# A change to a kernel

A Trainium2 kernel in raw Bass. Each change is traced through the code before it is run; then its result is given, and at the end why.

## The inputs

From the reference program:

~~~python
kernel_name = 'mk_dlrm_tower_d1_rec_r8_34af9f'
~~~

The reference program's inputs, by name, type and shape:

~~~text
dense_ctx: float32 [512, 16]
ids: int32 [512, 24]
tbl_0: float32 [125000, 16]
tbl_1: float32 [1000, 16]
tbl_2: float32 [125000, 16]
tbl_3: float32 [1000, 16]
tbl_4: float32 [125000, 16]
tbl_5: float32 [1000, 16]
tbl_6: float32 [12500, 16]
tbl_7: float32 [1000, 16]
tbl_8: float32 [1250, 16]
tbl_9: float32 [125000, 16]
tbl_10: float32 [1000, 16]
tbl_11: float32 [1000, 16]
tbl_12: float32 [12500, 16]
tbl_13: float32 [1250, 16]
tbl_14: float32 [1000, 16]
tbl_15: float32 [1000, 16]
tbl_16: float32 [1250, 16]
tbl_17: float32 [1000, 16]
tbl_18: float32 [125000, 16]
tbl_19: float32 [12500, 16]
tbl_20: float32 [125000, 16]
tbl_21: float32 [1000, 16]
tbl_22: float32 [1250, 16]
tbl_23: float32 [125000, 16]
W_top1: float32 [208, 512]
b_top1: float32 [512]
W_top2: float32 [512, 256]
b_top2: float32 [256]
W_top3: float32 [256, 1]
L0_rec_W0: float32 [576, 64]
L0_rec_W1: float32 [1536, 64]
L0_rec_W2: float32 [1536, 64]
~~~

## The kernel

This version passes the check below.

~~~python
import concourse.bass as bass
from concourse import mybir
from contextlib import ExitStack
import numpy as np
F32 = mybir.dt.float32
BF16 = mybir.dt.bfloat16
I32 = mybir.dt.int32
ALU = mybir.AluOpType
ACT = mybir.ActivationFunctionType
AX = mybir.AxisListType
B, F, D, H = 512, 24, 16, 64
PARTS = 3
UNIT_B = 64
UNITS = B // UNIT_B
GB = 8
GROUPS = UNIT_B // GB
CG = GROUPS // 2
CHUNK = CG * GB * D
POS = 2 * CHUNK
FH = F // 2
TS = 2
DMA_STEPS = ((2,4),(4,7),(7,12))
PAIRS = F * (F + 1) // 2
PT = 3
PR = PAIRS // PT
W0K = 6
W0R = F * F // W0K
GF = (FH + 1) * GB
RING = 6
PAD_AT = 9
FIRST_LATE = 2
D_CTX, N1, N2 = 16, 512, 256
M1, M2 = N1 // 128, N2 // 128
C_PAIR, C_SPREAD = 0, PAIRS
C_JOIN = C_SPREAD + TS * 128
C_EYE = C_JOIN + F
C_SEL = C_EYE + 64
C_F32 = 128 + GB
BATCHES = ((0, 6), (6, 2))
def dlrm_tower(nc, a, out):
    ctx = ExitStack()
    with ctx:
        def sb(name, shape, dt=F32):
            return ctx.enter_context(nc.sbuf_tensor(name, shape, dt))
        def ps(name, cols=512):
            return ctx.enter_context(nc.psum_tensor(name, [128, cols], F32))
        def sem(name):
            return ctx.enter_context(nc.semaphore(name))
        lookup = sb("lookup_sb", [128, (UNITS + 1) * FH], I32)
        rows = sb("rows", [128, UNITS, FH], I32)
        sel_f32 = sb("sel_f32", [128, C_SEL])
        sel = sb("sel", [128, C_SEL], BF16)
        cf = sb("cf", [128, C_F32])
        fold = sb("fold", [W0R, W0K, PAIRS])
        w0 = sb("w0", [W0R, W0K, H])
        w0p = sb("w0p", [PR, PT, H])
        w1 = sb("w1", [128, FH, H])
        w2 = sb("w2", [128, FH, H])
        wt1a = sb("wt1a", [128, N1])
        wt1b = sb("wt1b", [H + D_CTX, N1])
        wt2 = sb("wt2", [128, M1, N2])
        wt3 = sb("wt3", [128, M2])
        b1 = sb("b1", [128, M1])
        b2 = sb("b2", [128, M2])
        emb = sb("emb", [128, 2, FH * D])
        rest = sb("rest", [128, FH * D])
        xs = sb("xs", [128, D, 64], BF16)
        xt = sb("xt", [128, 2, POS], BF16)
        xf = sb("xf", [F, POS])
        xf_dram = nc.dram_tensor("xf_dram", (2, F, POS), F32, kind="Internal").ap()
        xspread = sb("xspread", [128, FH - TS, POS])
        xdiag = sb("xdiag", [128, 2, GROUPS, F + 1, GB])
        sq = sb("sq", [PR, PT, 2, CHUNK])
        x1 = sb("x1", [128, 2, POS])
        prod = sb("prod", [128, RING, POS])
        x2 = sb("x2", [128, CHUNK])
        x2t = sb("x2t", [128, CG, 128])
        gram = sb("gram", [128, UNITS * FH * UNIT_B])
        z12 = sb("z12", [128, B])
        z3d = sb("z3d", [H + D_CTX, B])
        h1 = sb("h1", [128, M1, B])
        h2 = sb("h2", [128, M2, B])
        y = sb("y", [1, B])
        spread_ps = [ps(f"spread{i}", POS) for i in range(2)]
        x2_ps, x1_ps, pair_ps, misc = ps("x2_ps"), ps("x1_ps"), ps("pair_ps"), ps("misc")
        misc_bf = misc[:, :].bitcast(BF16)
        ids_in, rows_done, sel_in, sel_done, cf_in = (sem(n) for n in (
            "ids_in", "rows_done", "sel_in", "sel_done", "cf_in"))
        w0_in, w1_in, w2_in, top_in, pad_done, ones_done = (sem(n) for n in (
            "w0_in", "w1_in", "w2_in", "top_in", "pad_done", "ones_done"))
        gathered = [sem("gathered_even"), sem("gathered_odd")]
        split_step, split_done = sem("split_step"), sem("split_done")
        w0p_mm, w0p_done = sem("w0p_mm"), sem("w0p_done")
        xt_mm, xt_done = sem("xt_mm"), sem("xt_done")
        xf_mm, xf_done, xf_stored = sem("xf_mm"), sem("xf_done"), sem("xf_stored")
        spread_in = [sem(f"spread_in{i}") for i in range(len(DMA_STEPS))]
        join_mm, xdiag_done = sem("join_mm"), sem("xdiag_done")
        pair_mm, sq_done = sem("pair_mm"), sem("sq_done")
        x1_mm, x1_done, z1_done = sem("x1_mm"), sem("x1_done"), sem("z1_done")
        spread_mm, prod_done, x2_mm, x2_done = sem("spread_mm"), sem("prod_done"), sem("x2_mm"), sem("x2_done")
        x2t_mm, x2t_done = sem("x2t_mm"), sem("x2t_done")
        gram_mm, gram_done = sem("gram_mm"), sem("gram_done")
        z3_mm, z3_half, z3_done, h1_mm, h1_done = sem("z3_mm"), sem("z3_half"), sem("z3_done"), sem("h1_mm"), sem("h1_done")
        h2_mm, h2_done, y_mm, y_done, stored = (sem(n) for n in ("h2_mm", "h2_done", "y_mm", "y_done", "stored"))
        eye_f = cf[:, 0:128]
        block_mask = cf[:, 128:128 + GB]
        spread_halves = [s[:, CHUNK * c:CHUNK * (c + 1)] for s in spread_ps for c in range(2)]
        pair_banks = [pair_ps[:, :]] + [spread_halves[i] for i in (2, 3, 0, 1, 2)]
        first_pairs = [pair_ps[:, :], x2_ps[:, :]] + spread_halves
        h2_banks = (spread_halves[0:M2], (pair_ps, x1_ps))
        y_banks = (spread_halves[2], misc)
        block = ctx.enter_context(nc.Block())
        def all_units(engine, unit):
            unit(0, 0, True, False)
            with engine.Fori(0, (UNITS - 2) // 2) as i:
                for s in range(2):
                    unit(2 * i + 1 + s, 1 - s, False, False)
            unit(UNITS - 1, 1, False, True)
        @block.sync
        def _(sp):
            sp.dma_start(lookup[:, :], a["lookup"][:, :]).then_inc(ids_in, 16)
            sp.dma_start(fold[:, :, :], a["const_fold"].rearrange("(k p) n -> p k n", p=W0R)).then_inc(w0_in, 16)
            sp.dma_start(w0[:, :, :], a["L0_rec_W0"].rearrange("(k p) o -> p k o", p=W0R)).then_inc(w0_in, 16)
            sp.dma_start(cf[:, :], a["const_f32"][:, :]).then_inc(cf_in, 16)
            for w, name, got in ((w1, "L0_rec_W1", w1_in), (w2, "L0_rec_W2", w2_in)):
                by_step = a[name].rearrange("(q t h) o -> q h t o", q=2, t=FH)
                for q in range(2):
                    sp.dma_start(w[H * q:H * q + H, :, :], by_step[q]).then_inc(got, 16)
            def spread(v, half, is_first):
                sp.wait_ge(xf_done, 2 * v + 2)
                sp.dma_start(xf_dram[half], xf[:, :]).then_inc(xf_stored, 16)
                sp.wait_ge(xf_stored, 16 * v + 16)
                for got, (t0, t1) in zip(spread_in, DMA_STEPS):
                    if not is_first:
                        sp.wait_ge(prod_done, FH * v - (FH - t1))
                    for q in range(2):
                        src = xf_dram[half, FH * q + t0:FH * q + t1, :]
                        sp.dma_start(xspread[H * q:H * q + H, t0 - TS:t1 - TS, :],
                                     src.unsqueeze(0).broadcast_to([H, t1 - t0, POS])).then_inc(got, 16)
            def unit(u, half, is_first, is_last):
                if not is_last:
                    spread(u + 1, 1 - half, False)
            spread(0, 0, True)
            all_units(sp, unit)
            sp.wait_ge(y_done, len(BATCHES))
            sp.dma_start(out.rearrange("b o -> o b"), y[:, :]).then_inc(stored, 16)
            sp.wait_ge(stored, 16)
        @block.gpsimd
        def _(pool):
            pool.wait_ge(ids_in, 16)
            by_unit = lookup[:, :].rearrange("p (u f) -> p u f", f=FH)
            nc.gpsimd.tensor_tensor(rows[:, :, :], by_unit[:, 0:UNITS, :],
                                    by_unit[:, UNITS:, :].broadcast_to([128, UNITS, FH]),
                                    ALU.add).then_inc(rows_done, 1)
            pool.wait_ge(rows_done, 1)
            for u in range(UNITS):
                if u >= 2:
                    pool.wait_ge(split_done, u - 1)
                for f in range(FH):
                    if u == 0 and f == PAD_AT:
                        nc.gpsimd.memset(xs[:, :, PARTS * FH:], 0.0).then_inc(pad_done, 1)
                    nc.gpsimd.indirect_dma_start(
                        out=emb[:, u % 2, D * f:D * (f + 1)], out_offset=None, in_=a["tables"][:, :],
                        in_offset=bass.IndirectOffsetOnAxis(ap=rows[:, u, f:f + 1], axis=0),
                    ).then_inc(gathered[u % 2], 16)
        @block.tensor
        def _(pe):
            def spread(t, half):
                for c in range(2):
                    last = nc.tensor.matmul(spread_ps[t % 2][:, CHUNK * c:CHUNK * (c + 1)],
                                            sel[:, C_SPREAD + 128 * t:C_SPREAD + 128 * (t + 1)],
                                            xt[:, half, CHUNK * c:CHUNK * (c + 1)], start=True, stop=True)
                last.then_inc(spread_mm, 1)
            def back(w, half, t, beside_front):
                if t == 2:
                    pe.wait_ge(x2_done, w + 1)
                    if beside_front:
                        pe.wait_ge(xf_done, 2 * w + 6)
                    for g in range(CG):
                        last = nc.tensor.transpose(misc[:, 128 * g:128 * (g + 1)], x2[:, 128 * g:128 * (g + 1)], eye_f)
                    last.then_inc(x2t_mm, 1)
                if t == 4:
                    pe.wait_ge(x2t_done, w + 1)
                    if beside_front:
                        pe.wait_ge(sq_done, 6 * w + 14)
                    for c, sums in enumerate((misc, pair_ps)):
                        for g in range(CG):
                            for q in range(2):
                                last = nc.tensor.matmul(
                                    sums[H * q:H * q + H, GF * g:GF * g + (FH + q) * GB], x2t[:, g, H * c:H * c + H],
                                    xdiag[:, half, CG * c + g, FH * q:FH * q + FH + q, :].rearrange("p f b -> p (f b)"),
                                    start=True, stop=True)
                        last.then_inc(gram_mm, 1)
            def join(v, half, behind):
                pe.wait_ge(xf_done, 2 * v + 2)
                if behind:
                    pe.wait_ge(gram_done, 2 * v - 2)
                for g in range(GROUPS):
                    last = nc.tensor.matmul(misc[:, F * g:F * (g + 1)], xt[:, half, 128 * g:128 * (g + 1)],
                                            sel[:, C_JOIN:C_JOIN + F], start=True, stop=True)
                last.then_inc(join_mm, 1)
            def front(v, half, t, is_first, behind):
                if t == 0:
                    for d in range(D):
                        for q in range(2):
                            last = nc.tensor.transpose(misc_bf[64 * q:64 * q + 64, UNIT_B * d:UNIT_B * (d + 1)],
                                                       xs[64 * q:64 * q + 64, d, :],
                                                       sel[64 * q:64 * q + 64, C_EYE:C_EYE + 64])
                    last.then_inc(xt_mm, 1)
                if t == 1:
                    pe.wait_ge(xt_done, v + 1)
                    for c in range(2):
                        last = nc.tensor.matmul(misc[64 * c:64 * c + F, :], sel[:, C_JOIN:C_JOIN + F],
                                                xt[:, half, CHUNK * c:CHUNK * (c + 1)], start=True, stop=True)
                    last.then_inc(xf_mm, 1)
                for i in {1: (0,), 2: (1,), 3: (2, 3), 4: (4, 5)}.get(t, ()):
                    if i == 5 and not is_first:
                        pe.wait_ge(sq_done, 6 * v + 2)
                    k, c = i // 2, i % 2
                    nc.tensor.matmul((first_pairs if is_first else pair_banks)[i][0:PR, :],
                                     sel[:, C_PAIR + PR * k:C_PAIR + PR * (k + 1)],
                                     xt[:, half, CHUNK * c:CHUNK * (c + 1)], start=True, stop=True).then_inc(pair_mm, 1)
                if t == 3 and is_first:
                    join(v, half, behind)
                if t in (3, 5, 6):
                    k = (3, 5, 6).index(t)
                    pe.wait_ge(sq_done, 6 * v + 2 * k + 2)
                    if k == 0 and not is_first:
                        pe.wait_ge(x1_done, 4 * v)
                    for c in range(2):
                        last = nc.tensor.matmul(x1_ps[H * c:H * c + H, :], w0p[:, k, :], sq[:, k, c, :],
                                                start=(k == 0), stop=(k == PT - 1))
                    if k == PT - 1:
                        last.then_inc(x1_mm, 1)
                if t == 6 and not is_first:
                    join(v, half, behind)
            g_all = gram[:, :].rearrange("p (u f b) -> p f u b", f=FH, b=UNIT_B)
            def mlp(n, step):
                u0, un = BATCHES[n]
                cols = slice(UNIT_B * u0, UNIT_B * (u0 + un))
                width = UNIT_B * un
                hidden = [bank[:, 0:width] for bank in spread_halves]
                if step == 0:
                    pe.wait_ge(gram_done, 2 * (u0 + un))
                    pe.wait_ge(x1_done, 4 * UNITS)
                    for t in range(0, FH, 2):
                        for s in range(2):
                            last = nc.tensor.matmul(x1_ps[H * s:H * s + H, 0:width], w2[:, t + s, :],
                                                    g_all[:, t + s, u0:u0 + un, :], start=(t == 0), stop=(t == FH - 2))
                    last.then_inc(z3_mm, 1)
                if step == 1:
                    pe.wait_ge(z1_done, u0 + un)
                    if n == 1:
                        pe.wait_ge(y_done, 1)
                    for m in range(M1):
                        nc.tensor.matmul(hidden[m], wt1a[:, 128 * m:128 * (m + 1)], z12[:, cols], start=True, stop=False)
                if step == 2:
                    pe.wait_ge(z3_done, n + 1)
                    for m in range(M1):
                        nc.tensor.matmul(hidden[m], wt1b[:, 128 * m:128 * (m + 1)], z3d[:, cols], start=False,
                                         stop=True).then_inc(h1_mm, 1)
                if 3 <= step < 3 + M1:
                    k = step - 3
                    pe.wait_ge(h1_done, M1 * n + (max(k + 1, M2) if n == 0 else k + 1))
                    for m in range(M2):
                        last = nc.tensor.matmul(h2_banks[n][m][:, 0:width], wt2[:, k, 128 * m:128 * (m + 1)],
                                                h1[:, k, cols], start=(k == 0), stop=(k == M1 - 1))
                        if k == M1 - 1:
                            last.then_inc(h2_mm, 1)
                if step == 3 + M1:
                    for k in range(M2):
                        pe.wait_ge(h2_done, M2 * n + k + 1)
                        last = nc.tensor.matmul(y_banks[n][0:1, 0:width], wt3[:, k:k + 1], h2[:, k, cols],
                                                start=(k == 0), stop=(k == M2 - 1))
                    last.then_inc(y_mm, 1)
            def unit(u, half, is_first, is_last):
                late = FIRST_LATE if is_first else 0
                for t in range(FH):
                    if t == late and not is_last:
                        pe.wait_ge(split_done, u + 2)
                        pe.wait_ge(xdiag_done, u + 1)
                        if is_first:
                            front(u + 1, 1 - half, 0, False, False)
                    pe.wait_ge(prod_done, FH * u + t + 1)
                    if t == 0:
                        spread(TS - 1, half)
                    if t >= FH - (TS - 1) and not is_last:
                        spread(t - (FH - (TS - 1)), 1 - half)
                    if t == late and not is_last and not is_first:
                        front(u + 1, 1 - half, 0, False, True)
                    if t == 0 and not is_first:
                        pe.wait_ge(x2_done, u)
                    for c in range(2):
                        last = nc.tensor.matmul(x2_ps[H * c:H * c + H, :], w1[:, t, :],
                                                prod[:, t % RING, CHUNK * c:CHUNK * (c + 1)],
                                                start=(t == 0), stop=(t == FH - 1))
                    last.then_inc(x2_mm, 1)
                    if t > late and not is_last:
                        front(u + 1, 1 - half, t - late, False, not is_first)
                    if not is_first:
                        back(u - 1, 1 - half, t, not is_last)
                    if is_last:
                        for step in MLP_STEPS.get(t, ()):
                            mlp(0, step)
            pe.wait_ge(pad_done, 1)
            pe.wait_ge(w0_in, 32)
            for k in range(PT):
                for r in range(W0K):
                    last = nc.tensor.matmul(misc[0:PR, H * k:H * (k + 1)], fold[:, r, PR * k:PR * (k + 1)], w0[:, r, :],
                                            start=(r == 0), stop=(r == W0K - 1))
            last.then_inc(w0p_mm, 1)
            pe.wait_ge(sel_done, 1)
            pe.wait_ge(cf_in, 16)
            pe.wait_ge(ones_done, 2)
            pe.wait_ge(w0p_done, 1)
            pe.wait_ge(split_done, 1)
            for t in range(7):
                front(0, 0, t, True, False)
            pe.wait_ge(w1_in, 32)
            for t in range(TS - 1):
                spread(t, 0)
            pe.wait_ge(w2_in, 32)
            pe.wait_ge(top_in, 16 * 7)
            all_units(pe, unit)
            mlp(0, 5)
            back(UNITS - 1, (UNITS - 1) % 2, 2, False)
            mlp(0, 6)
            back(UNITS - 1, (UNITS - 1) % 2, 4, False)
            mlp(0, 7)
            for step in range(4 + M1):
                mlp(1, step)
        @block.scalar
        def _(act):
            act.dma_start(sel_f32[:, :], a["const_sel"][:, :]).then_inc(sel_in, 16)
            for dst, src in ((wt1a[:, :], a["W_top1"][0:128, :]), (wt1b[:, :], a["W_top1"][128:, :]),
                             (wt2[:, :, :], a["W_top2"].rearrange("(k p) n -> p k n", p=128)), (wt3[:, :], a["W_top3"][:, :]),
                             (b1[:, :], a["b_top1"][:, :]), (b2[:, :], a["b_top2"][:, :]), (z3d[H:, :], a["dense_t"][:, :])):
                act.dma_start(dst, src).then_inc(top_in, 16)
            def copy(o, i):
                return nc.scalar.activation(o, i, ACT.Copy)
            def x2_copy(w):
                act.wait_ge(x2_mm, FH * (w + 1))
                copy(x2[:, :], x2_ps[:, :]).then_inc(x2_done, 1)
            def back(w, t):
                if t == 2:
                    act.wait_ge(x2t_mm, w + 1)
                    copy(x2t[:, :, :].rearrange("p g m -> p (g m)"), misc[:, :]).then_inc(x2t_done, 1)
                if t == 4:
                    for c, bank in enumerate((misc, pair_ps)):
                        act.wait_ge(gram_mm, 2 * w + c + 1)
                        sums = bank[:, 0:CG * GF].rearrange("p (g f b) -> p g f b", g=CG, b=GB)
                        here = gram[:, bass.ds(w * (FH * UNIT_B), FH * UNIT_B)]
                        here = here.rearrange("p (f c g b) -> p c g f b", f=FH, c=2, g=CG)
                        copy(here[:, c], sums[:, :, 0:FH, :])
                        zs = z12[H:2 * H, bass.ds(w * UNIT_B + c * CG * GB, CG * GB)]
                        copy(zs.rearrange("p (g b) -> p g b", g=CG), sums[H:2 * H, :, FH, :]).then_inc(gram_done, 1)
            def front(v, half, t, is_first):
                if t == 0:
                    act.wait_ge(xt_mm, v + 1)
                    copy(xt[:, half, :].rearrange("p (g d b) -> p g d b", g=GROUPS, d=D),
                         misc_bf.rearrange("p (d g b) -> p g d b", d=D, g=GROUPS)).then_inc(xt_done, 1)
                if t == 1 and not is_first:
                    act.wait_ge(xf_stored, 16 * v)
                    act.wait_ge(xf_mm, v + 1)
                    for c in range(2):
                        copy(xf[:, CHUNK * c:CHUNK * (c + 1)], misc[64 * c:64 * c + F, :]).then_inc(xf_done, 1)
                for i in {1: (0,), 2: (1,), 3: (2, 3), 4: (4, 5)}.get(t, ()):
                    if i == 0 and not is_first:
                        act.wait_ge(x1_mm, v)
                    act.wait_ge(pair_mm, 6 * v + i + 1)
                    nc.scalar.activation(sq[:, i // 2, i % 2, :], (first_pairs if is_first else pair_banks)[i][0:PR, :],
                                         ACT.Square).then_inc(sq_done, 1)
                if t == 6:
                    act.wait_ge(x1_mm, v + 1)
                    for c in range(1 if is_first else 2):
                        for q in range(2):
                            copy(x1[H * q:H * q + H, half, CHUNK * c:CHUNK * (c + 1)],
                                 x1_ps[H * c:H * c + H, :]).then_inc(x1_done, 1)
            def mlp(n, step):
                u0, un = BATCHES[n]
                cols = slice(UNIT_B * u0, UNIT_B * (u0 + un))
                width = UNIT_B * un
                if step == 0:
                    act.wait_ge(z3_mm, n + 1)
                    copy(z3d[0:H, cols], x1_ps[H:2 * H, 0:width]).then_inc(z3_half, 1)
                if step == 2:
                    for m in range(M1):
                        act.wait_ge(h1_mm, M1 * n + m + 1)
                        nc.scalar.activation(h1[:, m, cols], spread_halves[m][:, 0:width], ACT.Relu, bias=b1[:, m:m + 1]).then_inc(h1_done, 1)
                if step == 2 + M1:
                    for m in range(M2):
                        act.wait_ge(h2_mm, M2 * n + m + 1)
                        nc.scalar.activation(h2[:, m, cols], h2_banks[n][m][:, 0:width], ACT.Relu,
                                             bias=b2[:, m:m + 1]).then_inc(h2_done, 1)
                if step == 3 + M1:
                    act.wait_ge(y_mm, n + 1)
                    copy(y[:, cols], y_banks[n][0:1, 0:width]).then_inc(y_done, 1)
            def unit(u, half, is_first, is_last):
                late = FIRST_LATE if is_first else 0
                if not is_first:
                    x2_copy(u - 1)
                for t in range(FH):
                    if t >= late and not is_last:
                        front(u + 1, 1 - half, t - late, False)
                    if not is_first:
                        back(u - 1, t)
                    if is_last:
                        for step in MLP_STEPS.get(t, ()):
                            mlp(0, step)
            act.wait_ge(w0p_mm, 1)
            copy(w0p[:, :, :].rearrange("p k o -> p (k o)"), misc[0:PR, 0:PT * H]).then_inc(w0p_done, 1)
            for t in range(7):
                front(0, 0, t, True)
            act.wait_ge(top_in, 16 * 7)
            all_units(act, unit)
            x2_copy(UNITS - 1)
            back(UNITS - 1, 2)
            mlp(0, 6)
            back(UNITS - 1, 4)
            mlp(0, 7)
            for step in range(4 + M1):
                mlp(1, step)
        @block.vector
        def _(dve):
            def split(v, half, step):
                parts = xs[:, :, 0:PARTS * FH].rearrange("p d (s f) -> p s f d", s=PARTS)
                x = emb[:, half, :].rearrange("p (f d) -> p f d", d=D)
                r = rest[:, :].rearrange("p (f d) -> p f d", d=D)
                if step == 0:
                    dve.wait_ge(gathered[half], 8 * FH * (v - half) + 16 * FH)
                    nc.vector.tensor_copy(parts[:, 0], x).then_inc(split_step, 1)
                if step == 1:
                    dve.wait_ge(split_step, 3 * v + 1)
                    nc.vector.tensor_tensor(r, x, parts[:, 0], ALU.subtract).then_inc(split_step, 1)
                if step == 2:
                    dve.wait_ge(split_step, 3 * v + 2)
                    nc.vector.tensor_copy(parts[:, 1], r).then_inc(split_step, 1)
                if step == 3:
                    dve.wait_ge(split_step, 3 * v + 3)
                    nc.vector.tensor_tensor(parts[:, 2], r, parts[:, 1], ALU.subtract).then_inc(split_done, 1)
            def diagonal(v, half):
                dve.wait_ge(join_mm, v + 1)
                shape = [128, GROUPS, F, GB]
                x = misc[:, 0:GROUPS * F].rearrange("p (g f) -> p g f", g=GROUPS)
                nc.vector.tensor_tensor(xdiag[:, half, :, 0:F, :], x.unsqueeze(3).broadcast_to(shape),
                                        block_mask.unsqueeze(1).unsqueeze(1).broadcast_to(shape),
                                        ALU.mult).then_inc(xdiag_done, 1)
            def sum_x1(u, half):
                here = z12[0:H, bass.ds(u * UNIT_B, UNIT_B)].rearrange("p (g b) -> p g b", g=GROUPS)
                nc.vector.tensor_reduce(here, x1[0:H, half, :].rearrange("p (g d b) -> p g b d", g=GROUPS, d=D),
                                        AX.X, ALU.add).then_inc(z1_done, 1)
            def product(u, half, t, is_first):
                if t == 0:
                    dve.wait_ge(x1_done, 4 * u + 4)
                if t < TS:
                    dve.wait_ge(spread_mm, TS * u + t + 1)
                    x = spread_ps[t % 2][:, :]
                else:
                    got = [t0 <= t < t1 for t0, t1 in DMA_STEPS].index(True)
                    dve.wait_ge(spread_in[got], 32 * u + 32)
                    x = xspread[:, t - TS, :]
                if t >= RING or not is_first:
                    dve.wait_ge(x2_mm, FH * u + t - RING + 1)
                nc.vector.tensor_tensor(prod[:, t % RING, :], x, x1[:, half, :], ALU.mult).then_inc(prod_done, 1)
            def unit(u, half, is_first, is_last):
                late = FIRST_LATE if is_first else 0
                for t in range(FH):
                    if t == late and not is_last:
                        for s in range(4):
                            split(u + 1, 1 - half, s)
                    product(u, half, t, is_first)
                    if t == SUM_X1_STEP:
                        sum_x1(u, half)
                    if is_last and t == SUM_Z3_STEP:
                        sum_z3(0)
                    if t == DIAGONAL_STEP and not is_last:
                        diagonal(u + 1, 1 - half)
            def sum_z3(n):
                u0, un = BATCHES[n]
                cols = slice(UNIT_B * u0, UNIT_B * (u0 + un))
                dve.wait_ge(z3_half, n + 1)
                nc.vector.tensor_tensor(z3d[0:H, cols], x1_ps[0:H, 0:UNIT_B * un], z3d[0:H, cols],
                                        ALU.add).then_inc(z3_done, 1)
            dve.wait_ge(sel_in, 16)
            nc.vector.tensor_copy(sel[:, :], sel_f32[:, :]).then_inc(sel_done, 1)
            dve.wait_ge(cf_in, 16)
            for p in range(2):
                nc.vector.tensor_copy(xdiag[:, p, :, F, :],
                                      block_mask.unsqueeze(1).broadcast_to([128, GROUPS, GB])).then_inc(ones_done, 1)
            for s in range(4):
                split(0, 0, s)
            dve.wait_ge(xf_mm, 1)
            for c in range(2):
                nc.vector.tensor_copy(xf[:, CHUNK * c:CHUNK * (c + 1)], misc[64 * c:64 * c + F, :]).then_inc(xf_done, 1)
            diagonal(0, 0)
            dve.wait_ge(x1_mm, 1)
            for q in range(2):
                nc.vector.tensor_copy(x1[H * q:H * q + H, 0, CHUNK:], x1_ps[H:2 * H, :]).then_inc(x1_done, 1)
            all_units(dve, unit)
            sum_z3(1)
SUM_X1_STEP = 6
DIAGONAL_STEP = 11
MLP_STEPS = {7: (0,), 8: (1,), 9: (2,), 10: (3, 4)}
SUM_Z3_STEP = 9
def constants():
    pairs = [(i, j) for i in range(F) for j in range(i, F)]
    fold = np.zeros((F * F, PAIRS), np.float32)
    add = np.zeros((F, PAIRS), np.float32)
    for m, (i, j) in enumerate(pairs):
        add[i, m] = add[j, m] = 1
        if i != j:
            fold[i * F + j, m] = fold[j * F + i, m] = 0.5
        else:
            fold[i * F:(i + 1) * F, m] = -0.5
            fold[i::F, m] = -0.5
            fold[i * F + i, m] = 1
    spread = np.zeros((F, TS, 128), np.float32)
    for t in range(TS):
        spread[t, t, 0:H] = spread[t + FH, t, H:] = 1
    by_feature = np.concatenate([add, spread.reshape(F, -1), np.eye(F, dtype=np.float32)], axis=1)
    sel = np.zeros((128, C_SEL), np.float32)
    for q in range(2):
        sel[64 * q:64 * q + PARTS * FH, 0:C_EYE] = np.tile(by_feature[FH * q:FH * q + FH], (PARTS, 1))
        sel[64 * q:64 * q + 64, C_EYE:] = np.eye(64)
    const_f32 = np.zeros((128, C_F32), np.float32)
    const_f32[:, 0:128] = np.eye(128)
    const_f32[:, 128:] = np.tile(np.eye(GB), (D, 1))
    return fold, sel, const_f32
def kernel(**inputs):
    import concourse.bacc as bacc
    from concourse.bass_utils import run_bass_kernel_spmd as run
    nc = bacc.Bacc("TRN2", target_bir_lowering=False, num_devices=1)
    arrays = {n: np.ascontiguousarray(x) for n, x in inputs.items()}
    arrays["dense_t"] = np.ascontiguousarray(arrays.pop("dense_ctx").T)
    tables = [arrays.pop(f"tbl_{f}") for f in range(F)]
    first = np.cumsum([0] + [t.shape[0] for t in tables[:-1]]).astype(np.int32)
    arrays["tables"] = np.concatenate(tables, axis=0)
    ids = arrays.pop("ids").reshape(UNITS, UNIT_B, 2, FH).transpose(2, 1, 0, 3).reshape(128, UNITS * FH)
    arrays["lookup"] = np.concatenate([ids, np.repeat(first.reshape(2, FH), UNIT_B, axis=0)], axis=1)
    for name in ("W_top3", "b_top1", "b_top2"):
        arrays[name] = np.ascontiguousarray(arrays[name].reshape(-1, 128).T)
    arrays["const_fold"], arrays["const_sel"], arrays["const_f32"] = constants()
    args = {n: nc.dram_tensor(n, x.shape, mybir.dt.from_np(x.dtype), kind="ExternalInput").ap()
            for n, x in arrays.items()}
    out = nc.dram_tensor("out", (B, 1), F32, kind="ExternalOutput").ap()
    dlrm_tower(nc, args, out)
    r = run(nc, [arrays], core_ids=[0])
    return r.results[0]["out"]
~~~

## The check

Each version is built for the chip and then run in the instruction-level simulator with its race detector on. The run must end, and the outputs must be finite and agree with the reference within bounds. A version can fail by a data race, a semaphore race, a deadlock, NaN or inf, wrong values, a read of memory that it has not written, or a refusal by the build. The simulator fills memory that was never written with NaN and refuses most reads of bytes that still belong to an earlier tile.

## Change 1, to the kernel above

~~~diff
--- before.py
+++ after.py
@@ -284,8 +284,8 @@
                     pe.wait_ge(prod_done, FH * u + t + 1)
                     if t == 0:
                         spread(TS - 1, half)
-                    if t >= FH - (TS - 1) and not is_last:
-                        spread(t - (FH - (TS - 1)), 1 - half)
+                    if 8 <= t < 8 + TS - 1 and not is_last:
+                        spread(t - 8, 1 - half)
                     if t == late and not is_last and not is_first:
                         front(u + 1, 1 - half, 0, False, True)
                     if t == 0 and not is_first:
~~~

### Trace

1. The diff has one hunk, in the TensorE `unit`. The guard `t >= FH - (TS - 1)` becomes `8 <= t < 8 + TS - 1`, and the argument becomes `t - 8`. With FH = 12 and TS = 2, the old code ran `spread(0, 1 - half)` at t = 11; the new code runs it at t = 8. It touches `spread_ps[0]` (1024 fp32 columns, two banks, called `spread_halves[0]` and `[1]`), the reads of `xt[:, 1 - half]` and `sel`, and `spread_mm`.

2. Is the index still right? `8 <= t < 9` admits only t = 8, giving `spread(0, 1 - half)` once per unit that is not last. Shapes and operands are unchanged: two matmuls of 512 columns, each filling one bank. This part holds.

3. Is `xt` of the next unit ready? For v = u + 1, `front` step 1 runs `pe.wait_ge(xt_done, v + 1)`. It is at t = 3 in unit 0 (late = 2) and t = 1 elsewhere, both before t = 8. Closed.

4. Does `spread_mm` keep its meaning? TensorE issues tile 0 before the units, tile 1 at t = 0 of unit 0 (value 2), then tile 0 of unit 1 at t = 8 (value 3). DVE waits for `TS * u + t + 1`: 1 and 2 in unit 0, 3 and 4 in unit 1. Value 3 still means tile 0 of unit 1, and the increments all come from one engine in the same order.

5. Has DVE finished with the old contents of `spread_ps[0]`? Product t = 0 reads it and increments `prod_done`. TensorE at t = 8 has passed `prod_done >= 12u + 9`, which includes that read.

6. Who else uses those banks? `pair_banks` is `pair_ps`, then halves 2, 3, 0, 1, 2. So i = 3 is half 0 and i = 4 is half 1. TensorE writes i = 3 in `front` step 3 and i = 4 in step 4. ScalarE reads them with Square and increments `sq_done` to 6v + 4 and 6v + 5 respectively. The new write of both halves must follow both reads.

7. A middle unit, u = 3, v = 4, late = 0: `front` step 6 falls at t = 6 and waits `sq_done >= 6v + 2*2 + 2 = 30`. Its i = 4 read gives 29. The spread at t = 8 follows that wait, so both reads are complete. Unit 6 with v = 7 is the same: the wait is 48 and i = 4 gives 47. The last unit issues no next spread.

8. Unit 0, v = 1, late = 2: `front` step 3 is at t = 5, step 4 at t = 6, step 5 at t = 7, step 6 at t = 8. Step 3 waits `sq_done >= 8`; step 4's i = 5 guard also waits 8; step 5 waits 10. The i = 3 Square gives 10, so half 0 is free. The i = 4 Square gives 11. Step 6's wait for 12 is at t = 8, but `front` stands after `spread(t - 8, 1 - half)` and after the x2 matmuls in the loop body. At the spread, TensorE knows only `sq_done >= 10`.

9. Can another chain order the i = 4 Square before the spread? The preceding wait is `prod_done >= 9`. DVE product 8 in unit 0 needs `spread_in[2] >= 32`, filled by the DMA for unit 0, and `x2_mm >= 3` from TensorE. Neither follows a ScalarE Square of v = 1. `back` is not called in unit 0, and `join(1)` runs later, in step 6. The t = 8 wait on `x1_done` by DVE does not exist either; only t = 0 waits for it, at 4, for v = 0. Nothing orders the read.

10. What overlaps? In `spread(0, 1)` the c = 1 matmul writes `spread_ps[0][:, 512:1024]` on all 128 partitions. The Square of i = 4 reads that bank on partitions 0 to 99. The Trainium skill's PSUM page states that a TensorE write and a ScalarE read in one bank and quadrant at once collide, and the hardware does not arbitrate. DVE pacing may often leave time for the Square, but pacing gives no happens-before edge.

11. Weighed together: counts, addresses and the steady units hold, and no added wait could form a cycle. The remaining fault is in unit 0 at t = 8, where half 1 is rewritten with `sq_done` known only to 10 while its reader signals 11. A race detector should report this unordered write before any value is affected.

Verdict before the run: it fails with a data race (chance of passing: 5 in 100).

### Result

The version failed with a data race.

~~~text
PsumBankConflict: PSUM bank conflict (core 0): PE WRITE(spread0) and the earlier Activation READ(spread0) both use PSUM bank 1, partitions 0-31, and nothing orders them: the earlier instruction is Activation instruction #26 and engine PE is only synchronized with Activation instructions through #25.
Prior Instruction I-1228 : ACT Activation wait:S[pair_mm]>=11 out=[dt.float32@sq_set+2048:[[3072, 100], [1, 512]]] in=[dt.float32@spread0_set+512:[[1024, 100], [1, 512]], 0, 1, 0] func=ActivationFunctionType.Square  update:S[sq_done]++1
Current Instruction I-619 :  PE Matmult out=[dt.float32@spread0_set+512:[[1024, 128], [1, 512]]] in=[dt.bfloat16@xt_set+1536:[[2048, 128], [1, 512]], dt.bfloat16@sel_set+300:[[644, 128], [1, 128]]] start_tensor_calc=True stop_tensor_calc=True tile_size=(128, 128) tile_position=(0, 0)  update:S[spread_mm]++1
~~~

## Trying a fix

Steps 8 to 10 found this fault: I-619 is the c = 1 matmul of `spread(0, 1)`, I-1228 the Square at `pair_mm` 11. PE must know `sq_done` at 6u + 11 before that spread; a wait there keeps the new position.

~~~diff
--- before.py
+++ after.py
@@ -286,4 +286,5 @@
                         spread(TS - 1, half)
                     if 8 <= t < 8 + TS - 1 and not is_last:
+                        pe.wait_ge(sq_done, 6 * u + 11)
                         spread(t - 8, 1 - half)
                     if t == late and not is_last and not is_first:
~~~

In unit 0 the wait is for 11, the increment of the i = 4 Square, so both halves are free. Its matmul is issued at t = 6, and nothing ScalarE needs up to that Square comes from t = 8, so no cycle forms. In later units step 6 already waited for 6u + 12, so the new wait adds nothing. All increments come from ScalarE in order. A second fault hidden behind the first is the small remaining risk. Chance of passing: 95 in 100.

The patched version passed the check.

The run confirms that the wait for `6 * u + 11` orders the moved spread after both Squares in unit 0; the patched version was not run on a chip. This cures the fault and keeps t = 8. In unit 0 the c = 0 matmul, whose bank is free at 10, now waits for 11 as well. The later units carry a wait already met.

## Why change 1 failed

The rule is that a TensorE write to a PSUM bank must be ordered after another engine's earlier read in the same bank and quadrant, for example by a wait for the count which that read signals, by a wait for the count which a later compute instruction of the same engine signals, or by a chain of waits through other engines. It comes from the PSUM page: overlapping accesses to one bank and quadrant raise `PSUM_COLLISION` and return wrong data. So a chip is exposed too, and a late Square would read the new spread. Before the change, t = 11 stood after front step 6 and its wait.

The trace in hindsight. The forecast was right, and step 8 decided it. The message confirms step 10's bank and ScalarE reader, and step 9's finding that no other chain orders the Square. Step 7's arithmetic, 30 against 29 and 48 against 47, holds for later units, where `late` is 0. The trace named no second fault, and the patched version showed none.

To carry over. When a PSUM write is moved earlier in a software pipeline, compare the highest value waited for before it on the semaphore of its bank's last reader with the value which that reader signals, and look for another chain if it falls short. Do this separately for the first unit when its stages are shifted by an offset such as `FIRST_LATE`.
